# A change to a kernel

A Trainium2 kernel in raw Bass. Each change is traced through the code before it is run; then its result is given, and at the end why.

## The inputs

From the reference program:

~~~python
kernel_name = 'mk_gnn_preln_d1_gnn_r8_da88e5'
~~~

The reference program's inputs, by name, type and shape:

~~~text
x: float32 [12500, 128]
src: int32 [412500]
dst: int32 [412500]
edge_attr_64: float32 [412500, 64]
L0_gnn_Wn: float32 [128, 128]
L0_gnn_bn: float32 [128]
L0_gnn_Wq: float32 [128, 128]
L0_gnn_bq: float32 [128]
L0_gnn_Wk: float32 [128, 128]
L0_gnn_bk: float32 [128]
L0_gnn_Wv: float32 [128, 128]
L0_gnn_bv: float32 [128]
L0_gnn_We: float32 [64, 128]
L0_gnn_be: float32 [128]
L0_gnn_A1: float32 [384, 128]
L0_gnn_b1: float32 [128]
L0_gnn_A2: float32 [128, 8]
L0_gnn_b2: float32 [8]
L0_gnn_gamma: float32 [128]
L0_gnn_beta: float32 [128]
~~~

## The kernel

This version passes the check below. Parts that the changes do not touch are left out, as marked.

~~~python
from collections import namedtuple
from contextlib import ExitStack
import concourse.bass as bass
from concourse import mybir
P = 128
PER = 8
GE = P * PER
UNROLL = 4
COPIES = 4
HALF = PER // 2
WIN = 64
EPS = 1e-5
# ... lines 13 to 23 left out
START = 76
# ... lines 25 to 59 left out
Scores = namedtuple("Scores", "inside units first u_total u_rows q_bits lo_b onehot low mid raised kept ps_lo ps_z ps_s ps_sum u_in "
# ... lines 61 to 70 left out
def known(s):
    return isinstance(s, int)
def at_least(s, n):
    return (not known(s)) or s >= n
# ... lines 75 to 79 left out
def gnn_layer(nc, x, src, dst, edge, Wn, bn, Wq, bq, Wk, bk, Wv, bv, We, be, A1, b1, A2, b2,
# ... lines 81 to 118 left out
    with ExitStack() as ctx:
# ... lines 120 to 125 left out
        ident = sb("ident", [P, P])
# ... lines 127 to 139 left out
        win = sb("win", [P, UNROLL, 2 * D])
# ... lines 141 to 157 left out
        with ExitStack() as st:
# ... lines 159 to 235 left out
            with nc.Block() as block:
                @block.gpsimd
                def _(pool):
                    nc.gpsimd.memset(dgroup[:, CH - 1, :], 0).then_inc(made, 1)
                    nc.gpsimd.memset(eps[:], EPS).then_inc(made, 1)
                    nc.gpsimd.memset(ident[:], 0.0).then_inc(made, 1)
# ... lines 242 to 246 left out
                    nc.gpsimd.memset(win[:], 0.0).then_inc(made, 1)
# ... lines 248 to 253 left out
                    nc.gpsimd.affine_select(out=ident[:], in_=ident[:], compare_op=ALU.not_equal, fill=1.0,
# ... lines 255 to 278 left out
                    def add_bias(s, u):
# ... lines 280 to 282 left out
                        if at_least(s, 2):
# ... lines 284 to 350 left out
                def _(pe):
                    pe.wait_ge(made, N_MADE)
                    pe.wait_ge(w_in, 16 * FIRST_LOADS)
                    pe.transpose(ps_w[:, 0, 0:P], wq[:], ident[:])
                    pe.transpose(ps_w[:, 0, P:2 * P], wk[:], ident[:])
                    pe.transpose(ps_w[:, 0, 2 * P:2 * P + DE], we[:], ident[0:DE, 0:DE]).then_inc(w_turned, 1)
# ... lines 357 to 365 left out
                    def turn(s, u):
                        pe.wait_ge(xn_ready, s + 1)
                        if at_least(s, 2):
                            pe.wait_ge(hT_ready, s - 1)
                        for k in range(tiles(s)):
                            last = pe.transpose(ps_t[:, u % 2, k * P:(k + 1) * P], xn[:, u % 2, k, :], ident[:])
                        last.then_inc(turned, 1)
                    def project(s, u):
# ... lines 374 to 376 left out
                        for k in range(tiles(s)):
                            if at_least(s, 1) and k < ON_DVE:
                                pe.wait_ge(tab_ready, s * (2 * ON_DVE) - 2 * (ON_DVE - 1 - k))
                            elif at_least(s, 1):
# ... lines 381 to 390 left out
                    for c in range(CH):
                        pe.matmul(ps_w[:, 0, c * P:(c + 1) * P], dmin[:, c:c + 1].to_broadcast([P, P]), ident[:],
                                  start=True, stop=True)
                        last = pe.matmul(ps_w[:, 1, c * P:(c + 1) * P], dspan[:, c:c + 1].to_broadcast([P, P]), ident[:],
# ... lines 395 to 397 left out
                def _(act):
# ... lines 399 to 404 left out
                    def normal(s, u):
                        act.wait_ge(scale_chain, s * 2 + 2)
                        if at_least(s, 2):
# ... lines 408 to 413 left out
                    def relu(s, u):
                        act.wait_ge(turned, s + 1)
                        if at_least(s, 2):
# ... lines 417 to 419 left out
                    def copy_last(s, u):
                        act.wait_ge(m_ready, (s + 1) * NB)
                        if at_least(s, 2):
                            act.wait_ge(pool_tab_ready, (s - 1) * 2)
                        nc.scalar.activation(raw[:, u % 2, :], ps_m[:, NB - 1, :], ACT.Copy).then_inc(raw_ready, 1)
# ... lines 425 to 435 left out
                def _(dve):
# ... lines 437 to 455 left out
                    def add_bias(s, u):
                        if at_least(s, 2):
# ... lines 458 to 470 left out
                    def constants():
# ... lines 472 to 478 left out
                        nc.vector.tensor_copy(ident_b[:], ident[:]).then_inc(ready, 1)
                        nc.vector.tensor_copy(before_b[:], tri_f[:]).then_inc(ready, 1)
                    def weights_of():
# ... lines 482 to 486 left out
                        for u in range(UNROLL):
                            op = nc.vector.tensor_copy(win[0:DE, u, D:2 * D], ps_w[0:DE, 1, 2 * D:3 * D])
# ... lines 489 to 532 left out
        def one_by_one(lo, hi, step):
            for s in range(lo, hi):
                step(s, s % UNROLL)
        def looped(eng, lo, hi, step):
            assert lo % UNROLL == 0 and (hi - lo) % UNROLL == 0
            with eng.Fori(0, (hi - lo) // UNROLL) as i:
                for k in range(UNROLL):
                    step(i * UNROLL + (lo + k), k)
        LOOPS_END = UNROLL * (LAST // UNROLL)
        def group_steps(eng, step):
            one_by_one(0, UNROLL, step)
            looped(eng, UNROLL, LOOPS_END, step)
            one_by_one(LOOPS_END, NG, step)
# ... lines 546 to 604 left out
        def make_z(pe, o, i, k):
            g, n = i * o.units + k, o.ps_z.shape[1]
# ... lines 607 to 610 left out
            for c in range(UNIT):
                pe.matmul(o.ps_z[:, k % n, c, :], o.u_rows[:, k % r, c, 1:U0], ident[:], is_transpose=True,
                          start=(c == 0), stop=False, skip_group_check=True)
            pe.wait_ge(o.one_ready, g + 1)
            for m in range(BITS):
                last = pe.matmul(o.ps_z[:, k % n, :, :].rearrange("p c e -> p (c e)"), o.q_bits[:, k % r, m * D:(m + 1) * D],
# ... lines 617 to 664 left out
        def scale_z(act, o, i, k):
# ... lines 666 to 669 left out
            nc.scalar.activation(o.low[:, k % n, :, :], o.ps_z[:, k % o.ps_z.shape[1], :, :], ACT.Copy, scale=SLOPE
# ... lines 671 to 686 left out
        def leaky_z(dve, o, i, k):
# ... lines 688 to 691 left out
            nc.vector.tensor_tensor(o.mid[:, k % n, :, :], o.low[:, k % o.low.shape[1], :, :], o.ps_z[:, k % o.ps_z.shape[1], :, :], ALU.max
                                    ).then_inc(o.mid_ready, 1)
        with ExitStack() as st:
# ... lines 695 to 710 left out
            edges = tmp("edges", [P, UNROLL, PER, P])
            mixed = tmp("mixed", [P, 2, PER, P])
            hot = tmp("hot", [P, 2, PER, NBK], BF16)
            twos = tmp("twos", [P, HALF, NBK], BF16)
# ... lines 715 to 723 left out
            ps_e = psum("ps_e", [P, HALF, P])
            ps_early = psum("ps_early", [P, 512])
            ps_row = psum("ps_row", [P, 2, 2, 2 * D])
            ps_rank = psum("ps_rank", [P, 512])
            ps_dve = psum("ps_dve", [P, 512])
            ps_ls = psum("ps_ls", [P, 512])
            ps_s0 = ps_ls[:, 2 * P:]
            unit_made = sem("unit_made")
            o = Scores(inside=True, units=BODY, first=0, u_total=INSIDE,
# ... lines 733 to 736 left out
                       ps_lo=ps_ls[:, 0:2 * P].bitcast(BF16).rearrange("p (a c e) -> p a c e", a=1, c=UNIT),
                       ps_z=psum("ps_z0", [P, 1, UNIT, P]), ps_s=ps_s0, ps_sum=ps_s0,
                       u_in=[sem(f"u_in0_{r}") for r in range(RING)],
                       lo_ready=sem("lo_ready0"), lo_spread=unit_made, one_ready=sem("one_ready0"), z_ready=unit_made,
# ... lines 741 to 753 left out
            feats_ready = sem("feats_ready")
            onehot_ready = sem("onehot_ready")
            hot_ready = sem("hot_ready")
            twos_ready = sem("twos_ready")
            fours_ready = sem("fours_ready")
            full_ready = sem("full_ready")
            based = sem("based")
            held_ready = sem("held_ready")
            alike_ready = sem("alike_ready")
            slot_chain = sem("slot_chain")
            slot_ready = sem("slot_ready")
            limit_ready = sem("limit_ready")
            rows_made = sem("rows_made")
            row_done = sem("row_done")
            lo_done = sem("lo_done")
            base_set = sem("base_set")
            pass_seen = sem("pass_seen")
            ok_chain = sem("ok_chain")
            scattered = [sem(f"scattered{u}") for u in range(UNROLL)]
            q_in = [sem(f"q_in{u}") for u in range(UNROLL)]
            q_out = [sem(f"q_out{u}") for u in range(UNROLL)]
            q_top = sem("q_top")
            q_rest = sem("q_rest")
            q_mid = sem("q_mid")
            q_low = sem("q_low")
            early_in = [sem("early_in0"), sem("early_in1")]
            early_ready = sem("early_ready")
            early_spotted = sem("early_spotted")
            early_weighed = sem("early_weighed")
            early_summed = sem("early_summed")
            early_copied = sem("early_copied")
            early_out = sem("early_out")
            bounds = [0, FIRST] + list(range(SEG, NG, SEG)) + [NG]
            NSEG = len(bounds) - 1
            NQ = NT // 2
            STEADY = (QUICK - START) // UNROLL
            LAST_BODY = bodies(o) - 1
            END = units_left(o, LAST_BODY) - 1
            HELD_UP = [START + UNROLL * ((NT // 2 * p - AHEAD) // UNROLL) for p in range(DONE - 1)] + [QUICK + 4 * UNROLL]
            CHECKED = [p for p in range(DONE) if p != MASKED]
            AT_CUT = (CUT - 1 - START) // UNROLL
            LONG = 4 * UNROLL
            LONG_UNITS = LONG * 5 // 2
            FAST = (LOOPS_END - QUICK) // LONG
            FIRST_UNIT = [j * 5 // 2 for j in range(LONG + 1)]
            assert NT * (DONE - 1) - (STEADY * BODY + LONG_UNITS) > 2 * AHEAD
            assert START % UNROLL == 0 and (LOOPS_END - QUICK) % LONG == 0 and NG - LOOPS_END == 3
            assert STEADY * BODY + LONG_UNITS * FAST + 6 == INSIDE and LONG_UNITS % BODY == 0 and QUICK >= START + NT // 2 * (DONE - 2)
# ... lines 802 to 807 stand in the diff
            def early_row(b, q):
                return place_of(q % 2, b)[1]
            def wait_turned(eng, s, b):
                if known(s) and s == 0:
                    eng.wait_ge(begun, b + 1)
                else:
                    eng.wait_ge(rows_made, s * HALF - (HALF - 1 - 2 * b))
            def wait_ranked(eng, s):
                if known(s) and s == 0:
                    eng.wait_ge(begun, 2)
                else:
                    eng.wait_ge(rows_made, s * HALF - 1)
            def staged(u):
                return o.u_rows[:, u, :, :].rearrange("p c f -> p (c f)")[:, 0:2 * D].rearrange("p (t f) -> p t f", t=2)
            def bits_of(u, m):
                return o.q_bits[:, 2 * u:2 * u + 2, m * D:(m + 1) * D]
            def split_here(s, late):
                return (not known(s)) or 0 <= s - PREP - late < NQ
            def steady(eng, first, end, step):
                with eng.Fori(first, end) as i:
                    for j in range(UNROLL):
                        early = (i * UNROLL + (j - FIRST_BODY * UNROLL), i * 2 + (j // 2 - FIRST_BODY * 2), j) if first > FIRST_BODY else None
                        step(i * UNROLL + (START + j), j, [(i, 2 * j), (i, 2 * j + 1)], early)
            def quick(eng, first, end, step):
                with eng.Fori(first, end) as i:
                    for j in range(LONG):
                        units = [unit_of(o, i * (LONG_UNITS // BODY) + STEADY, n) for n in range(FIRST_UNIT[j], FIRST_UNIT[j + 1])]
                        n = QUICK - SUMS + j
                        step(i * LONG + (QUICK + j), j % UNROLL, units, (i * LONG + n, i * (LONG // 2) + n // 2, j % UNROLL))
            def one_body(i, step):
                for j in range(UNROLL):
                    s = i * UNROLL + START + j
                    step(s, j, [(i, 2 * j), (i, 2 * j + 1)], early_at(s))
            def last_body(step):
# ... lines 842 to 847 stand in the diff
                else:
                    steady(eng, 1, FIRST_BODY - 1, step)
                    raise_first()
                    one_body(FIRST_BODY - 1, step)
                one_body(FIRST_BODY, step)
                steady(eng, FIRST_BODY + 1, STEADY, step)
                quick(eng, 0, FAST, step)
                last_body(step)
            with nc.Block() as block:
                @block.sync
                def _(sp):
                    def load_indices(c):
                        g0, g1 = bounds[c], min(bounds[c + 1], FULL)
                        if c:
                            sp.wait_ge(index_in, 32 * c)
                        if c >= 2:
                            sp.wait_ge(index_chain, 4 * (c - 1))
                        for there, here in ((src, src_c), (dst, dst_c)):
                            sp.dma_start(here[:, c % 2, 0:g1 - g0, :], there[g0 * GE:g1 * GE].rearrange("(g p j) -> p g j", p=P, j=PER)
                                         ).then_inc(index_in, 16)
                            if c == NSEG - 1:
                                sp.dma_start(here[:, c % 2, g1 - g0:g1 - g0 + 1, :],
                                             there[TAIL0:E].rearrange("(g p j) -> p g j", p=P, j=PER)).then_inc(index_in, 16)
                    def empty(b, h):
                        sp.dma_start(slots_tab[h][bass.ds(b * CAPS[h] + FILLED[h] * P, TAILS[h] * P), :].rearrange("(p c) f -> p c f", p=P),
                                     no_row[:].to_broadcast([P, TAILS[h], RW])).then_inc(emptied[h], 16)
                    def load_edges(s, u):
                        e0 = group_edges(s)
                        if at_least(s, UNROLL):
                            wait_turned(sp, s - UNROLL, 1)
                            sp.sem_inc(passed, 1)
                        sp.dma_start(edges[:, u, :, 0:DE], edge[bass.ds(e0, GE), :].rearrange("(p j) f -> p j f", p=P)
                                     ).then_inc(edges_in[u], 16)
                    def load_window(s, u):
                        if at_least(s, UNROLL):
                            sp.wait_ge(rows_made, s * HALF - HALF * (UNROLL - 1))
                        sp.sem_inc(passed, 1)
                        row = sp.value_load(base_i[0:1, bass.ds(s, 1)], min_val=0, max_val=N - WIN)
                        sp.dma_start(win[DE:P, u, :], kv_tab[bass.ds(row, WIN), :]).then_inc(win_in[u], 16)
                    def load(s, u):
                        if in_group(s, 0):
                            load_edges(s, u)
                        load_window(s - 1, (u - 1) % UNROLL)
                    def load_q(n, u):
                        if at_least(n, UNROLL):
                            sp.wait_ge(q_low, n - (UNROLL - 1))
                            sp.sem_inc(passed, 1)
                        sp.dma_start(staged(u), nodes_of(q_tab, n * 2, 2)).then_inc(q_in[u], 16)
# ... lines 896 to 929 left out
                    def load_one(t, p):
                        b = 2 * (t - START) - NT * p
                        load_both(t, t % UNROLL, t - START if p < 2 else None, p, NT * p + b, NT * p + b, b, early_at(t))
                    def load_span(p, first, end):
                        b0 = 2 * (first - START) - NT * p
                        n0 = first - SUMS
                        with sp.Fori(0, (end - first) // UNROLL) as i:
                            for j in range(UNROLL):
                                b = i * 8 + (b0 + 2 * j)
                                n = n0 + j
                                load_both(i * UNROLL + (first + j), (first + j) % UNROLL, i * UNROLL + (first - START + j) if p < 2 else None,
# ... lines 941 to 944 left out
                    def load_pass(p):
                        first = START + NT // 2 * p
# ... lines 947 to 986 left out
                    with sp.If(flag):
# ... lines 988 to 993 left out
                        one_by_one(3, 8, load)
                        load_indices(2)
                        looped(sp, 8, PREP, load)
                        load_indices(3)
                        one_by_one(PREP, 20, load_prep)
                        load_indices(4)
                        looped(sp, 20, 32, load_prep)
                        load_indices(5)
                        looped(sp, 32, 44, load_prep)
                        load_indices(6)
                        looped(sp, 44, 56, load_prep)
                        load_indices(7)
                        looped(sp, 56, 60, load_prep)
                        one_by_one(60, 68, load_prep)
                        looped(sp, 68, START, load)
                        for u in range(UNROLL):
                            sp.wait_ge(q_out[u], 16 * ((NQ + UNROLL - 1 - u) // UNROLL))
                        for p in range(DONE - 1):
                            load_pass(p)
                        load_quick()
                        load(NG, NG % UNROLL)
                @block.gpsimd
                def _(pool):
                    def scatter(s, u, h):
                        pool.wait_ge(slot_ready, s + 1)
                        pool.wait_ge(lo_done, s + 1)
                        for k in range(0, HALF, 2):
                            pool.wait_ge(row_done, s * HALF + (k + 2))
                            pool.sem_inc(passed, 1)
                            for j in range(2 * k, 2 * k + 4):
                                pool.indirect_dma_start(slots_tab[h], bass.IndirectOffsetOnAxis(slot_i[:, u, j:j + 1], 0),
                                                        rows[:, u, j, :], None).then_inc(scattered[u], 16)
                    flag = pool.value_load(local_i[0:1, 0:1], min_val=0, max_val=1)
                    with pool.If(flag):
                        nc.gpsimd.memset(rows[:, :, :, 2 * D + 1:RW], 0.0).then_inc(padded, 1)
                        one_by_one(0, UNROLL, lambda s, u: scatter(s, u, 0))
                        looped(pool, UNROLL, EARLY, lambda s, u: scatter(s, u, 0))
                        pool.wait_ge(emptied[0], 16 * NT)
                        looped(pool, EARLY, CUT - 2, lambda s, u: scatter(s, u, 0))
                        pool.wait_ge(emptied[1], 16 * NT)
                        one_by_one(CUT - 2, CUT + 2, lambda s, u: scatter(s, u, 0 if s < CUT else 1))
                        looped(pool, CUT + 2, SPREAD, lambda s, u: scatter(s, u, 1))
                        pool.wait_ge(early_ready, 1)
                        nc.gpsimd.partition_all_reduce(first_top[:, 1:2], first_top[:, 0:1], P, RMAX).then_inc(early_ready, 1)
                        looped(pool, SPREAD, LOOPS_END, lambda s, u: scatter(s, u, 1))
                        one_by_one(LOOPS_END, NG, lambda s, u: scatter(s, u, 1))
                        for u in range(UNROLL):
                            pool.wait_ge(scattered[u], 16 * PER * ((NG + UNROLL - 1 - u) // UNROLL))
                @block.tensor
                def _(pe):
                    def turn_half(s, u, b):
# ... lines 1045 to 1054 stand in the diff
                        if at_least(s, 1):
                            pe.wait_ge(based, s)
                        for j in range(2):
                            pe.matmul(ps_rank[:, 0:NBK], before_b[:], fours[:, u % 2, j, :], start=(j == 0), stop=False,
                                      skip_group_check=True)
                        for j in range(2):
# ... lines 1061 to 1075 stand in the diff
                        make_rows(s, u, 0)
                        make_rows(s, u, 1)
                        turn_half(s + 1, (u + 1) % UNROLL, 1)
# ... lines 1079 to 1099 stand in the diff
                        if has_unit(o, i, k + 1):
                            spread_lo(pe, o, *unit_of(o, i, k + 1))
                        if ended(o, i, k - 2):
                            sum_heads(pe, o, *ended(o, i, k - 2))
                        make_z(pe, o, i, k).then_inc(unit_made, 1)
                    def sum_early(n, b, q):
                        pe.wait_ge(early_spotted, n + 1)
                        pe.wait_ge(early_weighed, n + 1)
                        if q % 2 == 0 and not (known(b) and b == 0):
                            pe.wait_ge(early_copied, b)
                        for c in range(UNIT):
                            last = pe.matmul(ps_early[:, 0:D], early_spot[:, q % 2, c, :], early_v[:, q, c, 0:D],
                                             start=(q % 2 == 0 and c == 0), stop=(q % 2 == 1 and c == UNIT - 1), skip_group_check=True)
                        if q % 2 == 1:
                            last.then_inc(early_summed, 1)
                    def both(s, u, units, early):
                        v, more, late = (u + 1) % UNROLL, in_group(s, 1), len(units) // 2
                        if more:
                            turn_half(s + 1, v, 0)
                        make_rows(s, u, 0)
                        make_rows(s, u, 1)
                        for n in units[:late]:
                            unit(*n)
                        if more:
                            turn_half(s + 1, v, 1)
                            rank(s + 1, v)
                        make_rows(s, u, 2)
                        make_rows(s, u, 3)
                        for n in units[late:]:
                            unit(*n)
                        if early is not None:
                            sum_early(*early)
                    flag = pe.value_load(local_i[0:1, 0:1], min_val=0, max_val=1)
                    with pe.If(flag):
# ... lines 1134 to 1139 stand in the diff
                        spread_lo(pe, o, 0, 0).then_inc(unit_made, 1)
                        both_steps(pe, both)
                        batch_heads(pe, o, LAST_BODY, END).then_inc(unit_made, 1)
                        sum_heads(pe, o, LAST_BODY, END).then_inc(unit_made, 1)
                @block.scalar
# ... lines 1145 to 1151 stand in the diff
                                act.wait_ge(scattered[u], count(s, u, 16 * PER, -UNROLL))
                            act.wait_ge(hot_ready, s + 1)
                            nc.scalar.activation(rows[:, u, :, D], lo_all[:, bass.ds(s, 1), :].rearrange("p a j -> p (a j)"),
                                                 ACT.Copy).then_inc(lo_done, 1)
# ... lines 1156 to 1162 stand in the diff
                    def top_bits(n, u):
                        act.wait_ge(q_in[u], count(n, u, 16))
                        if at_least(n, UNROLL):
                            act.wait_ge(q_out[u], count(n, u, 16, -UNROLL))
                        nc.scalar.activation(bits_of(u, 0), staged(u), ACT.Copy).then_inc(q_top, 1)
                    def step(s, u):
                        copy_rows(s, u, 0)
                        copy_feats(s + 1, (u + 1) % UNROLL, 0)
                        copy_rows(s, u, 1)
                        copy_rows(s, u, 2)
                        copy_feats(s + 1, (u + 1) % UNROLL, 1)
                        copy_rows(s, u, 3)
                    def prep_step(s, u):
                        if split_here(s, 1):
                            middle_bits(s - (PREP + 1), (u - 1) % UNROLL)
                        if split_here(s, 0):
                            top_bits(s - PREP, u)
                        step(s, u)
                    def unit(i, k):
                        scale_z(act, o, i, k)
                        if ended(o, i, k - 1):
                            raise_heads(act, o, *ended(o, i, k - 1))
                    def raise_first():
                        act.wait_ge(early_ready, 2)
                        nc.scalar.mul(first_top[:, 2:3], first_top[:, 1:2], -1.0 / H).then_inc(early_ready, 1)
                        act.wait_ge(early_ready, 3)
                        nc.scalar.activation(early_weight[:], score[:, 0:SOONER * NT * UNIT], ACT.Exp, bias=first_top[:, 2:3], scale=1.0 / H
                                             ).then_inc(early_ready, 1)
                    def weigh_early(n, b, q):
                        if known(n) and n == 0:
                            act.wait_ge(early_ready, 4)
                        act.wait_ge(early_in[q // 2], b // 2 * 32 + 32 if known(b) else (b - q // 2) * 16 + 32)
                        for c in range(UNIT):
                            at = b * UNIT + (q % 2 * (NT * UNIT) + c)
                            op = nc.scalar.activation(early_v[:, q, c, 0:D], early_v[:, q, c, 0:D], ACT.Copy, scale=early_weight[:, bass.ds(at, 1)])
                        op.then_inc(early_weighed, 1)
                    def copy_part(b):
                        act.wait_ge(early_summed, b + 1)
                        if not (known(b) and b == 0):
                            act.wait_ge(early_out, b * 16)
                        nc.scalar.activation(early_part[:], ps_early[:, 0:D], ACT.Copy).then_inc(early_copied, 1)
                    def store_part(b):
                        act.wait_ge(early_copied, b + 1)
                        act.dma_start(part_tab[:, bass.ds(b * D, D)], early_part[:]).then_inc(early_out, 16)
                    def both(s, u, units, early):
                        late = len(units) // 2
                        copy_rows(s, u, 0)
                        if in_group(s, 1):
                            copy_feats(s + 1, (u + 1) % UNROLL, 0)
                        copy_rows(s, u, 1)
                        if early is not None and early[2] % 2 == 0 and not (known(early[1]) and early[1] == 0):
                            copy_part(early[1] - 1)
                        for n in units[:late]:
                            unit(*n)
                        if early is not None:
                            weigh_early(*early)
                        copy_rows(s, u, 2)
                        if in_group(s, 1):
                            copy_feats(s + 1, (u + 1) % UNROLL, 1)
                        copy_rows(s, u, 3)
                        for n in units[late:]:
                            unit(*n)
                        if early is not None and early[2] % 2 == 0 and not (known(early[1]) and early[1] == 0):
                            store_part(early[1] - 1)
                    flag = act.value_load(local_i[0:1, 0:1], min_val=0, max_val=1)
                    with act.If(flag):
# ... lines 1229 to 1234 stand in the diff
                        looped(act, PREP + UNROLL, 60, prep_step)
                        one_by_one(60, 64, prep_step)
                        looped(act, 64, START, step)
                        both_steps(act, both, raise_first)
                        raise_heads(act, o, LAST_BODY, END)
                        copy_part(NT - 1)
                        store_part(NT - 1)
                        act.wait_ge(early_out, 16 * NT)
                @block.vector
                def _(dve):
                    def indices(c):
                        g0, g1 = bounds[c], bounds[c + 1]
                        n = g1 - g0
                        dve.wait_ge(index_in, 32 * (c + 1) if c < NSEG - 1 else 32 * c + 64)
                        first = base_neg[:, g0:g1].rearrange("p (g k) -> p g k", k=1).to_broadcast([P, n, PER])
                        nc.vector.tensor_tensor(rel_all[:, g0:g1, :], dst_c[:, c % 2, 0:n, :], first, ALU.add)
                        nc.vector.tensor_scalar(share[:, 0:n, :], src_c[:, c % 2, 0:n, :], 0.5 - NT / 2, 1.0 / NT, ALU.add, ALU.mult
                                                ).then_inc(index_chain, 1)
                        dve.wait_ge(index_chain, 4 * c + 1)
                        nc.vector.tensor_scalar(share[:, 0:n, :], share[:, 0:n, :], WHOLE, None, ALU.add).then_inc(index_chain, 1)
                        dve.wait_ge(index_chain, 4 * c + 2)
                        nc.vector.tensor_scalar(lo_all[:, g0:g1, :], share[:, 0:n, :], -WHOLE, None, ALU.add).then_inc(index_chain, 1)
                        dve.wait_ge(index_chain, 4 * c + 3)
                        nc.vector.scalar_tensor_tensor(bkt_all[:, g0:g1, :], lo_all[:, g0:g1, :], -float(NT), src_c[:, c % 2, 0:n, :],
                                                       ALU.mult, ALU.add).then_inc(index_chain, 1)
                        dve.wait_ge(index_chain, 4 * c + 4)
                        if c == NSEG - 1:
                            nc.vector.tensor_tensor(bkt_all[:, LAST, :], bkt_all[:, LAST, :], dump[:], ALU.max
                                                    ).then_inc(index_chain, 1)
                            dve.wait_ge(index_chain, 4 * c + 5)
                    def one_hot(s, u):
                        if at_least(s, UNROLL):
                            wait_turned(dve, s - UNROLL, 1)
                        nc.vector.tensor_tensor(edges[:, u, :, DE:P],
                                                iota_p[:, 0:WIN].rearrange("p (a b) -> p a b", a=1).to_broadcast([P, PER, WIN]),
                                                rel_all[:, bass.ds(s, 1), :].rearrange("p a (j o) -> p (a j) o", o=1).to_broadcast([P, PER, WIN]),
                                                ALU.is_equal).then_inc(onehot_ready, 1)
                    def buckets(s):
                        return bkt_all[:, bass.ds(s, 1), :].rearrange("p a j -> p (a j)")
                    def bucket(s, u):
                        if at_least(s, 2):
                            wait_ranked(dve, s - 2)
                        nc.vector.tensor_tensor(hot[:, u % 2, :, :],
                                                iota_p[:, 0:NBK].rearrange("p (a b) -> p a b", a=1).to_broadcast([P, PER, NBK]),
                                                buckets(s).rearrange("p (j o) -> p j o", o=1).to_broadcast([P, PER, NBK]),
                                                ALU.is_equal).then_inc(hot_ready, 1)
                        dve.wait_ge(hot_ready, s + 1)
                        nc.vector.tensor_tensor(twos[:], hot[:, u % 2, 0:HALF, :], hot[:, u % 2, HALF:PER, :], ALU.add).then_inc(twos_ready, 1)
                        dve.wait_ge(twos_ready, s + 1)
                        nc.vector.tensor_tensor(fours[:, u % 2, :, :], twos[:, 0:2, :], twos[:, 2:HALF, :], ALU.add).then_inc(fours_ready, 1)
                    def compare(s):
                        nc.vector.tensor_tensor(alike[:], buckets(s).rearrange("p (j o) -> p j o", o=1).to_broadcast([P, PER, PER]),
                                                buckets(s).rearrange("p (o j) -> p o j", o=1).to_broadcast([P, PER, PER]),
                                                ALU.is_equal).then_inc(alike_ready, 1)
                    def last_free(s):
                        if at_least(s, 1):
# ... lines 1291 to 1293 left out
                    def pick(s, u):
                        wait_ranked(dve, s)
                        if at_least(s, 1):
# ... lines 1297 to 1306 left out
                    def slots(s, u, early, h):
                        if at_least(s, UNROLL):
# ... lines 1309 to 1381 left out
                    def find_first_top():
                        dve.wait_ge(o.scored, (FOUND - START) // UNROLL - 1)
# ... lines 1384 to 1411 left out
                    with dve.If(flag):
# ... lines 1413 to 1420 left out
                        one_by_one(0, UNROLL, early_step)
                        indices(1)
                        looped(dve, UNROLL, PREP, early_step)
                        indices(2)
                        one_by_one(PREP, PREP + UNROLL, prep_step)
                        looped(dve, PREP + UNROLL, 24, prep_step)
                        indices(3)
                        looped(dve, 24, 36, prep_step)
                        indices(4)
                        looped(dve, 36, 48, prep_step)
                        indices(5)
                        looped(dve, 48, 60, prep_step)
                        indices(6)
                        one_by_one(60, 64, prep_step)
                        looped(dve, 64, EARLY, early_step)
                        count_early()
                        check_pass(0)
                        looped(dve, EARLY, START - UNROLL, step)
                        indices(7)
                        one_by_one(START - UNROLL, START, step)
# ... lines 1441 to 1445 left out
                        for p in CHECKED[1:-1]:
                            stops[(HELD_UP[p] - START) // UNROLL] = lambda p=p: check_pass(p)
                        stops[(FOUND - START) // UNROLL] = find_first_top
# ... lines 1449 to 1534 left out
        with ExitStack() as st:
# ... lines 1536 to 1565 left out
            with ExitStack() as ps1:
# ... lines 1567 to 1569 left out
                o = Scores(inside=False, units=LEFT_BODY, first=INSIDE, u_total=NU - INSIDE,
# ... lines 1571 to 1574 left out
                           ps_lo=psum1("ps_lo", [P, 3, UNIT, P]), ps_z=psum1("ps_z", [P, 3, UNIT, P]), ps_s=psum1("ps_s", [P, 512]),
# ... lines 1576 to 1601 left out
        with ExitStack() as st:
# ... lines 1603 to 1616 left out
            with ExitStack() as s1:
# ... lines 1618 to 1621 left out
                edgeT = tmp1("edgeT", [P, 2, HALF, P])
# ... lines 1623 to 1651 left out
            with ExitStack() as ps2:
                sp_z = ps2.enter_context(nc.psum_tensor("sp_z", [P, 2, PER, P], F32))
                sp_e = ps2.enter_context(nc.psum_tensor("sp_e", [P, HALF, P], F32))
# ... lines 1655 to 1685 left out
        with nc.Block() as block:
            @block.sync
            def _(sp):
# ... lines 1689 to 1731 left out
                def load1(s, u):
                    e0 = group_edges(s)
                    if at_least(s, UNROLL):
# ... lines 1735 to 1740 left out
                def load2(s, u):
                    e0 = group_edges(s)
                    if at_least(s, UNROLL):
# ... lines 1744 to 1768 left out
            def _(pool):
# ... lines 1770 to 1784 left out
                def gather1(s, u):
                    pool.wait_ge(s_in[u], count(s, u, 48))
                    if at_least(s, UNROLL):
# ... lines 1788 to 1795 left out
                def gather2(s, u):
                    pool.wait_ge(i_in[u], count(s, u, 32))
                    if at_least(s, UNROLL):
# ... lines 1799 to 1803 left out
                def scatter2(s, u):
                    pool.wait_ge(row_chain, s * 3 + 3)
                    for j in range(PER):
                        if j % HALF == 0:
                            pool.wait_ge(x_copied, s * 2 + (j // HALF + 1))
                        if at_least(s, 1) or j:
# ... lines 1810 to 1841 left out
            def _(pe):
# ... lines 1843 to 1882 left out
                def turn1(s, u):
                    pe.wait_ge(s_in[u], count(s, u, 48))
                    if at_least(s, 1):
                        pe.wait_ge(sl_edgeT, s)
                    for k in range(HALF):
                        last = pe.transpose(sp_e[:, k, :], sl_edges[:, u, 2 * k:2 * k + 2, :].rearrange("p j f -> p (j f)"), ident[:])
                    last.then_inc(sl_turned, 1)
                def z1(s, u):
                    pe.wait_ge(sl_edgeT, s + 1)
                    pe.wait_ge(g_in[u], count(s, u, 32 * PER))
                    if at_least(s, 2):
                        pe.wait_ge(sl_mid_ready, s * 2 - 2)
                    for b in range(2):
                        lo = DE * b
                        pe.matmul(sp_z[:, u % 2, HALF * b:HALF * (b + 1), :].rearrange("p k e -> p (k e)"), w2[lo:lo + DE, :],
                                  edgeT[lo:lo + DE, u % 2, :, :].rearrange("p k e -> p (k e)"),
                                  start=True, stop=False, skip_group_check=True)
                        for k in range(HALF):
                            pe.matmul(sp_z[:, u % 2, HALF * b + k, :], kv_rows[:, u, 2 * k + b, D:2 * D], ident[:],
                                      start=False, stop=False, skip_group_check=True)
                            last = pe.matmul(sp_z[:, u % 2, HALF * b + k, :], sl_q[:, u, 2 * k + b, :], ident[:],
                                             start=False, stop=(k == HALF - 1), skip_group_check=True)
                        last.then_inc(sl_z, 1)
                def heads1(s, u):
                    pe.wait_ge(sl_mid_ready, s * 2 + 2)
                    if at_least(s, 1):
                        pe.wait_ge(sl_scored, s * 3 - 2)
                    for b in range(2):
                        for k in range(HALF):
                            j = 2 * k + b
                            last = pe.matmul(sp_s[:, j * H:(j + 1) * H], sl_mid[:, u % 2, HALF * b + k, :], a2[:], start=True, stop=True)
# ... lines 1914 to 1919 left out
                def spread_src(s, u):
                    pe.wait_ge(src_float, s + 1)
                    for b in range(2):
                        if at_least(s, 1):
                            pe.wait_ge(counted, s * 2 - (1 - b))
                        for j in range(HALF * b, HALF * (b + 1)):
                            last = pe.matmul(sp_src[:, j, :], src_f[:, u, j:j + 1].to_broadcast([P, P]), ident[:], start=True, stop=True)
                        last.then_inc(src_spread, 1)
                def combine(s, u):
                    for b in range(2):
                        pe.wait_ge(same_ready, s * 2 + (b + 1))
                        pe.wait_ge(weighed, s * 2 + (b + 1))
                        if at_least(s, 1):
                            pe.wait_ge(x_copied, s * 2 - (1 - b))
                        for j in range(HALF * b, HALF * (b + 1)):
# ... lines 1935 to 1947 left out
            def _(act):
# ... lines 1949 to 2016 left out
                def copy_edges(s, u):
                    act.wait_ge(sl_turned, s + 1)
                    if at_least(s, 2):
                        act.wait_ge(sl_z, s * 2 - 2)
                    nc.scalar.activation(edgeT[:, u % 2, :, :], sp_e[:], ACT.Copy).then_inc(sl_edgeT, 1)
                def scale1(s, u):
                    for b in range(2):
                        act.wait_ge(sl_z, s * 2 + (b + 1))
                        if at_least(s, 2):
                            act.wait_ge(sl_mid_ready, s * 2 - (3 - b))
                        h0, h1 = HALF * b, HALF * (b + 1)
                        nc.scalar.activation(sl_low[:, u % 2, h0:h1, :], sp_z[:, u % 2, h0:h1, :], ACT.Copy, scale=SLOPE
# ... lines 2029 to 2033 left out
                def prepare2(s, u):
                    act.wait_ge(i_in[u], count(s, u, 32))
                    if at_least(s, UNROLL):
# ... lines 2037 to 2039 left out
                    nc.scalar.activation(src_f[:, u, :], src_i[:, u, :], ACT.Copy).then_inc(src_float, 1)
                    nc.scalar.activation(w_now[:, u, :], sl_weight[:, bass.ds(s * PER, PER)], ACT.Copy).then_inc(w_ready, 1)
                def weigh2(s, u):
                    act.wait_ge(w_ready, s + 1)
                    act.wait_ge(kv_in[u], count(s, u, 16 * PER))
                    for b in range(2):
                        if at_least(s, 2):
                            act.wait_ge(x_made, s * 2 - (3 - b))
                        for j in range(HALF * b, HALF * (b + 1)):
                            op = nc.scalar.activation(w_rows[:, u % 2, j, :], kv_rows[:, u, j, 0:D], ACT.Copy, scale=w_now[:, u, j:j + 1])
                        op.then_inc(weighed, 1)
                def copy_sums(s, u):
                    for b in range(2):
                        act.wait_ge(x_made, s * 2 + (b + 1))
                        if b == 0 and at_least(s, UNROLL):
                            act.wait_ge(added, s * (16 * PER) - 16 * PER * (UNROLL - 1))
                        h0, h1 = HALF * b, HALF * (b + 1)
                        nc.scalar.activation(summed[:, u, h0:h1, :], sp_x[:, h0:h1, :], ACT.Copy).then_inc(x_copied, 1)
# ... lines 2058 to 2083 left out
            def _(dve):
# ... lines 2085 to 2205 left out
                def leaky1(s, u):
                    if at_least(s, 2):
                        dve.wait_ge(sl_s, s - 1)
                    for b in range(2):
                        dve.wait_ge(sl_low_ready, s * 2 + (b + 1))
                        h0, h1 = HALF * b, HALF * (b + 1)
# ... lines 2212 to 2224 left out
                def compare(s, u):
                    for b in range(2):
                        dve.wait_ge(src_spread, s * 2 + (b + 1))
                        if b == 0 and at_least(s, 2):
                            dve.wait_ge(x_made, s * 2 - 2)
                        h0, h1 = HALF * b, HALF * (b + 1)
                        nc.vector.tensor_tensor(same[:, u % 2, h0:h1, :], sp_src[:, h0:h1, :],
                                                src_f[:, u, h0:h1].rearrange("p (j a) -> p j a", a=1).to_broadcast([P, HALF, P]),
# ... lines 2233 to 2237 left out
                    if at_least(s, UNROLL):
# ... lines 2239 to 2308 left out
~~~

## The check

Each version is built for the chip and then run in the instruction-level simulator with its race detector on. The run must end, and the outputs must be finite and agree with the reference within bounds. A version can fail by a data race, a semaphore race, a deadlock, NaN or inf, wrong values, a read of memory that it has not written, or a refusal by the build. The simulator fills memory that was never written with NaN and refuses most reads of bytes that still belong to an earlier tile.

## Change 1, to the kernel above

~~~diff
--- before.py
+++ after.py
@@ -802,6 +802,15 @@
             FIRST_BODY = (SUMS - START) // UNROLL
             assert (SUMS - START) % UNROLL == 0 and SUMS + SOONER * NT == LOOPS_END and SOONER == 2
             assert START + NT // 2 * SOONER + 2 * UNROLL <= FOUND < SPREAD < RAISED < SUMS < QUICK and SPREAD > CUT + 2
+            lead_in = [True]
+            def before_scores(s):
+                return s < START if known(s) else lead_in[0]
+            def turned_bank(s, b):
+                return ps_ls[:].rearrange("p (k e) -> p k e", k=HALF) if b and before_scores(s) else ps_e
+            def row_bank(s, k):
+                if k < 2 or not before_scores(s):
+                    return ps_row[:, k % 2, :, :]
+                return (o.ps_z[:, 0, :, :].rearrange("p c e -> p (c e)") if k == 2 else ps_early[:]).rearrange("p (j f) -> p j f", j=2)
             def early_at(s):
                 n = s - SUMS
                 return (n, n // 2, n % UNROLL) if 0 <= n < SOONER * NT else None
@@ -842,6 +851,7 @@
                 for j in range(3):
                     step(LOOPS_END + j, j, [(LAST_BODY, 2 * j), (LAST_BODY, 2 * j + 1)], None)
             def both_steps(eng, step, raise_first=None):
+                lead_in[0] = False
                 one_body(0, step)
                 if raise_first is None:
                     steady(eng, 1, FIRST_BODY, step)
@@ -1045,10 +1055,13 @@
                         if b == 0:
                             pe.wait_ge(edges_in[u], count(s, u, 16))
                             pe.wait_ge(onehot_ready, s + 1)
-                        if b or at_least(s, 1):
+                        if before_scores(s):
+                            if at_least(s, 1):
+                                pe.wait_ge(feats_ready, s * 2 + (b - 1))
+                        else:
                             pe.wait_ge(feats_ready, s * 2 + b)
                         for k in range(HALF):
-                            last = pe.transpose(ps_e[:, k, :], edges[:, u, b * HALF + k, :], ident[:])
+                            last = pe.transpose(turned_bank(s, b)[:, k, :], edges[:, u, b * HALF + k, :], ident[:])
                         return last
                     def rank(s, u):
                         pe.wait_ge(fours_ready, s + 1)
@@ -1061,15 +1074,22 @@
                             last = pe.matmul(ps_rank[:, NBK:2 * NBK], ones_b[:].to_broadcast([P, P]), fours[:, u % 2, j, :], start=False,
                                              stop=(j == 1), skip_group_check=True)
                         return last
-                    def make_rows(s, u, k):
+                    def make_rows(s, u, k, warm=False):
                         if k == 0:
                             pe.wait_ge(win_in[u], count(s, u, 16))
                         if k % 2 == 0:
                             pe.wait_ge(feats_ready, s * 2 + (k // 2 + 1))
-                        if k >= 2 or at_least(s, 1):
+                        if before_scores(s):
+                            if at_least(s, 1):
+                                pe.wait_ge(row_done, s * HALF + (k - 3))
+                        else:
                             pe.wait_ge(row_done, s * HALF + (k - 1))
+                        bank = row_bank(s, k)
+                        if warm:
+                            for j in range(2 * HALF):
+                                pe.matmul(bank[:, j // 2 % 2, j % 2 * P:(j % 2 + 1) * P], ident[:], ident[:], start=True, stop=True)
                         for j in (2 * k, 2 * k + 1):
-                            last = pe.matmul(ps_row[:, k % 2, j % 2, :], mixed[:, u % 2, j, :], win[:, u, :], start=True, stop=True)
+                            last = pe.matmul(bank[:, j % 2, :], mixed[:, u % 2, j, :], win[:, u, :], start=True, stop=True)
                         last.then_inc(rows_made, 1)
                     def step(s, u):
                         turn_half(s + 1, (u + 1) % UNROLL, 0)
@@ -1079,21 +1099,14 @@
                         rank(s + 1, (u + 1) % UNROLL)
                         make_rows(s, u, 2)
                         make_rows(s, u, 3)
-                    def keep_warm():
-                        for k in range(HALF):
-                            pe.matmul(o.ps_z[:, 0, k, :], ident[:], ident[:], start=True, stop=True)
                     def warm_step(s, u):
                         turn_half(s + 1, (u + 1) % UNROLL, 0)
-                        make_rows(s, u, 0)
+                        make_rows(s, u, 0, True)
                         make_rows(s, u, 1)
-                        keep_warm()
-                        keep_warm()
                         turn_half(s + 1, (u + 1) % UNROLL, 1)
                         rank(s + 1, (u + 1) % UNROLL)
-                        make_rows(s, u, 2)
+                        make_rows(s, u, 2, True)
                         make_rows(s, u, 3)
-                        keep_warm()
-                        keep_warm()
                     def unit(i, k):
                         if ended(o, i, k - 1):
                             batch_heads(pe, o, *ended(o, i, k - 1))
@@ -1134,6 +1147,7 @@
                         turn_half(0, 0, 0).then_inc(begun, 1)
                         turn_half(0, 0, 1)
                         rank(0, 0).then_inc(begun, 1)
+                        lead_in[0] = True
                         one_by_one(0, UNROLL, step)
                         looped(pe, UNROLL, START - UNROLL, warm_step)
                         one_by_one(START - UNROLL, START, step)
@@ -1145,7 +1159,7 @@
                 def _(act):
                     def copy_feats(s, u, b):
                         wait_turned(act, s, b)
-                        nc.scalar.activation(mixed[:, u % 2, HALF * b:HALF * (b + 1), :], ps_e[:], ACT.Copy).then_inc(feats_ready, 1)
+                        nc.scalar.activation(mixed[:, u % 2, HALF * b:HALF * (b + 1), :], turned_bank(s, b)[:, :, :], ACT.Copy).then_inc(feats_ready, 1)
                     def copy_rows(s, u, k):
                         if k == 0:
                             if at_least(s, UNROLL):
@@ -1156,7 +1170,7 @@
                         act.wait_ge(rows_made, s * HALF + (k + 1))
                         nc.scalar.activation(
                             rows[:, u, 2 * k:2 * k + 2, 0:2 * U0].rearrange("p j (a c) -> p j a c", a=2)[:, :, :, 0:D],
-                            ps_row[:, k % 2, :, :].rearrange("p j (a c) -> p j a c", a=2), ACT.Copy).then_inc(row_done, 1)
+                            row_bank(s, k).rearrange("p j (a c) -> p j a c", a=2), ACT.Copy).then_inc(row_done, 1)
                     def middle_bits(n, u):
                         act.wait_ge(q_rest, n + 1)
                         nc.scalar.activation(bits_of(u, 1), staged(u), ACT.Copy).then_inc(q_mid, 1)
@@ -1229,6 +1243,7 @@
                         copy_feats(0, 0, 0)
                         copy_feats(0, 0, 1)
                         act.wait_ge(padded, 1)
+                        lead_in[0] = True
                         one_by_one(0, UNROLL, step)
                         looped(act, UNROLL, PREP, step)
                         one_by_one(PREP, PREP + UNROLL, prep_step)
~~~

### Trace

1. The diff, hunk by hunk.
- Helpers: `lead_in`, `before_scores`, `turned_bank` (b=1 to `ps_ls` in the lead-in, otherwise `ps_e`) and `row_bank` (k=2 to `ps_z0`, k=3 to `ps_early`).
- `both_steps`: sets `lead_in[0] = False`.
- PE `turn_half`: wait on `feats_ready` loosened, target through `turned_bank`.
- PE `make_rows`: wait on `row_done` loosened, target through `row_bank`, optional warm matmuls.
- PE `keep_warm` removed; `warm_step` passes `True` for k=0 and k=2.
- PE and Activation: `lead_in[0] = True` before the main steps.
- Activation `copy_feats` and `copy_rows`: sources through the two helpers.

2. Shapes. `ps_ls` is [P, 512]; split by HALF=4 it gives 4 x 128, the shape of `ps_e`. `ps_z0` is [P, 1, UNIT, P] and `ps_early` is [P, 512]. `row_bank` makes them two rows of 256 if 2*D is 256, which agrees with the `q_bits` slices of D columns feeding P-partition outputs. No new PSUM is allocated. Warm matmuls write `j // 2 % 2` and 128-column halves, inside the bank. TensorE writes PSUM and ScalarE reads it, so the operands are legal.

3. Do the looser waits in `turn_half` still protect each bank? For s=1, b=0 the wait is `feats_ready` >= 1, the copy of (0,0) out of `ps_e`. For s=1, b=1 it is >= 2, the copy of (0,1) out of `ps_ls`. For s=40 the values are 79 and 80, the copies of (39,0) and (39,1). Each bank is free when rewritten. At s=0 the banks have no earlier reader in this phase. This closes.

4. Do the `row_done` waits match four banks? `row_done` >= 4s + k - 3 is the copy of (s-1, k): s=1, k=0 needs 1; s=40, k=2 needs 159, the third copy of group 39. `bank` is picked and warmed after that wait, so the warm writes fall on a drained bank, and the real matmuls use `start=True` after them on the same queue. The Trainium skill's PSUM page says matmuls land in issue order. This closes.

5. Does Activation read only finished transposes? `wait_turned(act, s, b)` waits for `rows_made` >= 4s - 3 at b=0 and 4s - 1 at b=1. PE issues turn_half(s,0) before make_rows(s-1,0), whose increment is 4s-3, and turn_half(s,1) before make_rows(s-1,2), whose increment is 4s-1. `mixed[s % 2]` was last read by make_rows(s-2), finished by 4s-4. This closes.

6. Does the flag reach each engine's body correctly? Block bodies are traced in turn. PE sets True before its loops and False in `both_steps`; Activation, traced next, sets True again. Calls with s=0 are known and below START. This closes.

7. Do both engines agree at the edge s = START = 76? For a known s the helper tests `s < START`; for a loop expression it returns `lead_in[0]`. PE ends its lead-in with `one_by_one(START - UNROLL, START, step)`. At s=75 it calls turn_half(76, 0, 1) with the plain integer 76; `before_scores(76)` is False, the wait is `feats_ready` >= 153, and the target is `ps_e`.

8. Activation ends with `looped(act, 64, START, step)`, which passes `i * UNROLL + (lo + k)`. Its last trip stands for s=75, and `copy_feats(s + 1, ..., 1)` gets an expression, not an int. `before_scores` returns `lead_in[0]`, still True, because `both_steps` comes later. `turned_bank` therefore gives `ps_ls`. Activation reads `ps_ls` for group 76, half 1, while PE put that half in `ps_e`. The other half uses `ps_e` on both sides.

9. Is the row side split the same way? `copy_rows` in that loop has s up to 75 and PE has known s up to 75, so both see True. From 76 on both are False. No mismatch there.

10. What does the mistaken read meet? `ps_ls` holds turn_half(75,1), so `mixed` for group 76 half 1 would carry group 75's features. That copy starts on `rows_made` >= 303, follows copy_rows(75,2) on Activation, and raises `feats_ready` to 154.

11. Is it ordered against the next writer of `ps_ls`? After the 303rd `rows_made`, PE issues make_rows(75,3), which waits only for `row_done` >= 300, and then `spread_lo(pe, o, 0, 0)`. `ps_lo` is `ps_ls[:, 0:2 * P]`, the bank being read. The highest `feats_ready` value PE has waited for is 153; the first wait for 154 is turn_half(77,0), inside `both`, after `spread_lo`. The body of `spread_lo` is left out. Its field is `lo_ready0`, and the printed Activation `unit` contains only `scale_z` and `raise_heads`, so nothing printed ties that wait to value 154.

12. Could the old order have covered it? With Activation reading `ps_e`, no order with `ps_lo` was needed. The legitimate last lead-in read of `ps_ls`, (75,1), raises `feats_ready` to 152, and PE waits for 152 at turn_half(76,0). The read of step 8 alone is exposed. The skill's PSUM page treats a TensorE write beside a ScalarE read of one bank and quadrant as a collision, even at other addresses.

13. Other lent banks at the edge. `ps_z0` last held (75,2), copied at `row_done` 303; make_rows(76,0) waits 303 before any `make_z`. `ps_early` held (75,3), copied at 304; make_rows(76,1) waits 304, well before `sum_early`. Both close.

14. Weighing. The bank mismatch for group 76 half 1 is certain on every schedule and by itself would give wrong rows at the end. The same read is also unordered with PE's first `spread_lo` write into that bank, which the detector would meet during the run, before any output is compared. The left-out wait in `spread_lo` is the only thing that could hide the race and leave wrong values as the result. The forecast is a data race on `ps_ls`, with wrong values as the alternative.

Verdict before the run: it fails with a data race (chance of passing: 4 in 100).

### Result

The version failed with a data race.

~~~text
PsumBankConflict: PSUM bank conflict (core 0): PE WRITE(ps_ls) and the earlier Activation READ(ps_ls) both use PSUM bank 6, partitions 0-31, and nothing orders them: the earlier instruction is Activation instruction #803 and engine PE is only synchronized with Activation instructions through #800.
Prior Instruction I-16264 : ACT Activation wait:S[rows_made]>=R[Activation_tmp_16261] out=[dt.float32@mixed_set+512:[[2048, 128], [1, 512]]] in=[dt.float32@ps_ls_set:[[512, 128], [1, 512]], 0, 1, 0] func=ActivationFunctionType.Copy  update:S[feats_ready]++1
Current Instruction I-11830 :  PE Matmult wait:S[lo_ready0]>=1 out=[dt.bfloat16@ps_ls_set:[[1024, 128], [1, 128]]] in=[dt.bfloat16@ident_b_set:[[128, 128], [1, 128]], dt.bfloat16@lo_b0_set:[[16, 128], [0, 128]]] start_tensor_calc=True stop_tensor_calc=True is_transpose=True tile_size=(128, 128) tile_position=(0, 0) 
~~~

## Trying a fix

Step 8, with step 11 for the order, found this fault: I-16264 reads `ps_ls` into `mixed` at +512, half 1 of even group 76; I-11830, waiting only for `lo_ready0` >= 1, is its first `spread_lo`. Activation must receive 76 as an integer, as PE does.

~~~diff
--- before.py
+++ after.py
@@ -1250,5 +1250,6 @@
                         looped(act, PREP + UNROLL, 60, prep_step)
                         one_by_one(60, 64, prep_step)
-                        looped(act, 64, START, step)
+                        looped(act, 64, START - UNROLL, step)
+                        one_by_one(START - UNROLL, START, step)
                         both_steps(act, both, raise_first)
                         raise_heads(act, o, LAST_BODY, END)
~~~

The loop now covers 64 to 71, two whole trips, and groups 72 to 75 are plain integers, so `copy_feats(76, ..., 1)` reads `ps_e`. The last `ps_ls` copy is then (75, 1), `feats_ready` 152, which PE awaits before `spread_lo`. All increments keep their counts. `ps_z0` and `ps_early` are covered by `row_done` 303 and 304. The remaining risk lies in later users of the banks in left-out lines. Chance of passing: 91 in 100.

The patched version passed the check.

By the code, group 76 now reaches both engines as an integer at this edge; the pass shows that the check finds no further fault behind the first, in the left-out lines too. The patched version was not run on a chip. The patch cures the fault: both engines now use `ps_e` for that half. It adds no wait and keeps the four banks and the warm matmuls, giving up only one loop trip, now written out as four steps. The printed lines show no other such edge.

## Why change 1 failed

The rule comes from the message and the Trainium skill's PSUM page: a TensorE write and a ScalarE read of one bank and quadrant must be ordered, even at different addresses. Before the change `copy_feats` always read `ps_e`, so the form of `s` chose no bank, and no lead-in copy needed ordering against `spread_lo`. A chip would be harmed, by a possible collision and by the wrong bank's contents used for half 1 of group 76 on every schedule: group 75's half, unless `spread_lo` has overwritten it (not run).

The trace in hindsight. Step 8 decided it, with step 11 following the stray read to the write that races it; both hold. Step 11 rested on the left-out body of `spread_lo`; the message settles that its wait is `lo_ready0` >= 1 and does not cover the read. The wrong rows of step 14 come from the same line. The run stopped before outputs were compared, so they were not seen, and the patched version passes that comparison.

To carry over. When a helper picks a buffer by a test that treats a plain integer and a loop expression differently, compare producer and consumer at the phase edge, including `s + 1` calls, and check that the helper names the same buffer on each engine there, whichever form the index has.
